# A change to a kernel

A Trainium2 kernel in raw Bass. Each change is traced through the code before it is run; then its result is given, and at the end why.

## The inputs

From the reference program:

~~~python
kernel_name = 'mk_flamingo_gated_d1_seqx_r4_0ad9af'
~~~

The reference program's inputs, by name, type and shape:

~~~text
x: float32 [64, 128, 256]
ctx_1024: float32 [64, 128, 256]
g_xattn: float32 [1]
g_ffn: float32 [1]
L0_xattn_Wq: float32 [256, 256]
L0_xattn_bq: float32 [256]
L0_xattn_Wk: float32 [256, 256]
L0_xattn_bk: float32 [256]
L0_xattn_Wv: float32 [256, 256]
L0_xattn_bv: float32 [256]
L0_xattn_Wo: float32 [256, 256]
L0_xattn_bo: float32 [256]
L0_ffn_router_w1: float32 [256, 128]
L0_ffn_router_w2: float32 [128, 16]
L0_ffn_w1: float32 [16, 256, 512]
L0_ffn_w2: float32 [16, 256, 512]
L0_ffn_w3: float32 [16, 512, 256]
~~~

## The kernel

This version passes the check below. Parts that the changes do not touch are left out, as marked.

~~~python
from contextlib import ExitStack
import concourse.bass as bass
from concourse import mybir
F32 = mybir.dt.float32
F16 = mybir.dt.float16
ALU = mybir.AluOpType
ACT = mybir.ActivationFunctionType
AX_X = mybir.AxisListType.X
P = 128
HEADS = 16
HD = 16
PAIRS = HEADS // 2
# ... lines 13 to 17 left out
W_UP = 64.0
ATT_UP = 16.0
Y_DOWN = 1.0 / 64
HI, LO = 0, 1
def need(engine, semaphore, value):
    if isinstance(value, int) and value <= 0:
        return
    engine.wait_ge(semaphore, value)
def three_pass(eng, out, stationary, moving, ks, first=True, last=True):
    todo = [(k, a, b) for k in ks for a, b in ((HI, HI), (HI, LO), (LO, HI))]
    for n, (k, a, b) in enumerate(todo):
        mm = eng.matmul(out, stationary(a, k), moving(b, k), start=(first and n == 0),
                        stop=(last and n == len(todo) - 1), skip_group_check=True)
    return mm
def attention_phase(nc, io, keep, dims):
    NB, D, E, RH = dims["NB"], dims["D"], dims["E"], dims["RH"]
    K = D // P
    ctx = ExitStack()
    with ctx:
        def sb(name, shape, dt=F32):
            return ctx.enter_context(nc.sbuf_tensor(name, shape, dt))
        def bank(name):
            return ctx.enter_context(nc.psum_tensor(name, [P, 512], F32))
        def sem(name):
# ... lines 42 to 48 stand in the diff
        rw1 = sb("rw1", [P, 2, K, RH], F16)
        rw2_raw = sb("rw2_raw", [P, E])
        rw2 = sb("rw2", [P, 2, E], F16)
# ... lines 52 to 61 left out
        x_in = sb("x_in", [P, 2, D])
        c_in = sb("c_in", [P, 2, D])
        x_res = sb("x_res", [P, 2, D])
        ln_st = sb("ln_st", [P, 2, 6])
        ln_mv = sb("ln_mv", [P, 2, 2])
        ln_ve = sb("ln_ve", [P, 2])
        ln_rs = sb("ln_rs", [P, 2])
        xn = sb("xn", [P, D])
        xT = sb("xT", [P, 2, 2 * K, P], F16)
        qk = sb("qk", [P, 2 * D])
        rot_a = sb("rot_a", [P, 2 * D])
        rot_b = sb("rot_b", [P, 2 * D])
        qkr = sb("qkr", [P, 2 * D])
        QS = sb("QS", [P, PAIRS, 3, 32], F16)
        KS = sb("KS", [P, PAIRS, 2, 3, 2, HD], F16)
        QT = sb("QT", [96, PAIRS, P], F16)
# ... lines 78 to 85 stand in the diff
        att = sb("att", [P, HEADS, HD])
        attT = sb("attT", [P, 2, K, P], F16)
        x1 = sb("x1", [P, 2, D])
        h32 = sb("h32", [P, D])
        hT = sb("hT", [P, 2, K, P], F16)
        r_e = sb("r_e", [P, P])
        r_d = sb("r_d", [P, P])
        r_r = sb("r_r", [P, P])
        r_a = sb("r_a", [P, P])
        aT = sb("aT", [P, 2, P], F16)
        L = sb("L", [P, NB, E])
# ... lines 97 to 115 left out
        S_ps = [bank("S0_ps"), bank("S1_ps")]
        PT_ps = [bank("PT0_ps"), bank("PT1_ps")]
        qk_bank = bank("qk_bank")
        small = bank("small_ps")
# ... lines 120 to 127 stand in the diff
        fill_b = qk_bank[:, :].bitcast(F16).rearrange("p (h s) -> p h s", s=P)
        s_const_in = sem("const_in")
        s_w_in = sem("w_in")
# ... lines 131 to 140 left out
        s_x_in_done = sem("x_in_done")
        s_c_in_done = sem("c_in_done")
        s_xr_in = sem("xr_in")
        s_ln1_stat = sem("ln1_stat")
        s_ln1_mv = sem("ln1_mv")
        s_ln1_ve = sem("ln1_ve")
        s_ln1_rstd = sem("ln1_rstd")
        s_xn_ready = sem("xn_ready")
        s_xT_ps = sem("xT_ps")
        s_xT_hi = sem("xT_hi")
        s_xT_lo = sem("xT_lo")
        s_qk_ps = sem("qk_ps")
        s_v_done_ps = sem("v_done_ps")
        s_qk_sb = sem("qk_sb")
        s_v_sb = sem("v_sb")
        s_v_hi = sem("v_hi")
        s_v_lo = sem("v_lo")
        s_rot_cos = sem("rot_cos")
        s_rot_sin = sem("rot_sin")
        s_rot = sem("rot")
        s_qk_hi = sem("qk_hi")
        s_qk_lo = sem("qk_lo")
# ... lines 163 to 170 stand in the diff
        s_p_lo = sem("p_lo")
        s_pv = sem("pv")
        s_recip_den = sem("recip_den")
        s_att_sb = sem("att_sb")
        s_att_T = sem("att_T")
        s_attT_hi = sem("attT_hi")
        s_attT_lo = sem("attT_lo")
        s_o_done = sem("o_done")
# ... lines 179 to 181 left out
        s_ln2_stat = sem("ln2_stat")
        s_ln2_mv = sem("ln2_mv")
        s_ln2_ve = sem("ln2_ve")
        s_ln2_rstd = sem("ln2_rstd")
        s_h_sb = sem("h_sb")
        s_h_hi = sem("h_hi")
        s_h_lo = sem("h_lo")
        s_hT_ps = sem("hT_ps")
        s_hT_hi = sem("hT_hi")
        s_hT_lo = sem("hT_lo")
        s_r1 = sem("r1")
        s_r_exp = sem("r_exp")
        s_r_one = sem("r_one")
        s_r_rec = sem("r_rec")
        s_r_act = sem("r_act")
        s_a_hi = sem("a_hi")
        s_a_lo = sem("a_lo")
        s_r2 = sem("r2")
        s_logit = sem("logit")
# ... lines 201 to 215 left out
        s_tk_res = sem("tk_res")
        s_tk_T2 = sem("tk_T2")
        s_tk_pos = sem("tk_pos")
# ... lines 219 to 225 stand in the diff
                step(t, t % 2)
            with eng.Fori(0, (LOOP_TO - LOOP_FROM + 1) // 2) as j:
                for k in range(2):
                    step(2 * j + (LOOP_FROM + k), (LOOP_FROM + k) % 2)
            for t in range(LOOP_TO + 1, LAST):
                step(t, t % 2)
        def has(n):
            return not isinstance(n, int) or 0 <= n < NB
        def upto(n):
            return min(n, NB) if isinstance(n, int) else n
        block = ctx.enter_context(nc.Block())
# ... lines 237 to 243 stand in the diff
            sp.dma_start(rw1_raw[:, :, :], io["rw1"].rearrange("(c p) h -> p c h", p=P)).then_inc(s_w_in, 16)
            sp.dma_start(rw2_raw[:, :], io["rw2"]).then_inc(s_w_in, 16)
            for i, b in enumerate((io["bq"], io["bk"])):
                sp.dma_start(bqk[:, i, :], b.partition_broadcast(P)).then_inc(s_w_in, 16)
            for i, b in enumerate((io["bv"], io["bo"])):
                sp.dma_start(bvo[:, i, :], b.partition_broadcast(P)).then_inc(s_w_in, 16)
# ... lines 250 to 263 stand in the diff
                    sp.dma_start(x_res[:, par, :], io["x"][t]).then_inc(s_xr_in, 16)
                if has(t - 2):
                    need(sp, s_x1_out, 16 * (t - 2))
                    sp.wait_ge(s_x1_done, t - 1)
                    sp.dma_start(io["out"][t - 2], x1[:, par, :]).then_inc(s_x1_out, 16)
            sp.dma_start(x_in[:, 0, :], io["x"][0]).then_inc(s_x_in_done, 16)
            sp.dma_start(c_in[:, 0, :], io["ctx"][0]).then_inc(s_c_in_done, 16)
            slots(sp, step)
            sp.wait_ge(s_x1_out, 16 * NB)
        @block.gpsimd
        def _(pool):
            pool.memset(KS[:, :, :, :, :, :], 0.0).then_inc(s_zero_set, 1)
            pool.memset(V[:, :, HI, :, HD:HD + 1], 1.0).then_inc(s_v_ones, 1)
            pool.memset(V[:, :, LO, :, HD:HD + 1], 0.0).then_inc(s_v_ones, 1)
# ... lines 278 to 282 left out
            def rstd(n, which, mv, ve, rs, used):
                pool.wait_ge(mv, n + 1)
                pool.tensor_tensor(ln_ve[:, which:which + 1], ln_mv[:, which, 1:2], eps[:, :],
                                   ALU.add).then_inc(ve, 1)
                pool.wait_ge(ve, n + 1)
# ... lines 288 to 293 stand in the diff
                    pool.wait_ge(s_xr_in, 16 * (n + 1))
                    pool.tensor_tensor(x_res[:, 1 - par, :], x_res[:, 1 - par, :], bo_g[:, :],
                                       ALU.add).then_inc(s_xrb, 1)
# ... lines 297 to 311 stand in the diff
            pe.wait_ge(s_const_in, CONST_IN)
            pe.wait_ge(s_w_in, W_IN)
            for w in range(4):
                dst = [*S_ps, *PT_ps][w]
                for k in range(K):
                    for c in range(K):
                        mm = pe.transpose(dst[:, (k * K + c) * P:(k * K + c + 1) * P],
                                          w_raw[:, w, c, k * P:(k + 1) * P], ident[:, :])
                mm.then_inc(s_wT_ps, 1)
# ... lines 321 to 324 left out
            def scores(n, c):
                g = 4 * n + c
                if c == 0:
                    pe.wait_ge(s_qkT_sb, 3 * (n + 1))
                need(pe, s_exp_done, g - 1)
                for u in range(2):
                    mm = pe.matmul(S_ps[c % 2][:, 2 * P * u:2 * P * (u + 1)], QT[:, 2 * c + u, :],
                                   KT[:, 4 * c + 2 * u:4 * c + 2 * u + 2, :], start=True, stop=True)
                mm.then_inc(s_scores, 1)
            def turn_p(n, c):
# ... lines 335 to 337 left out
                for h in range(4):
                    mm = pe.transpose(PT_ps[c % 2][:, h * P:(h + 1) * P], Pr[:, c % 2, h, :], ident[:, :])
                mm.then_inc(s_p_T, 1)
            def weigh_v(n, c, par):
                g = 4 * n + c
# ... lines 343 to 349 stand in the diff
                    mm = three_pass(pe, att_ps[:, h, :], lambda a, k: PT[:, c % 2, a, hh, :],
                                    lambda b, k: V[:, par, b, h, :], [0])
# ... lines 352 to 402 stand in the diff
                                      ident16[:, :])
# ... lines 404 to 451 stand in the diff
                pe.transpose(S_ps[0][:, 0:P], Lg[:, :], ident[:, :]).then_inc(s_tk_T, 1)
                pe.wait_ge(s_tk_res, 2 * (g + 1))
                pe.transpose(S_ps[1][:, 0:P], t_pos[:, :], ident[:, :])
                pe.transpose(S_ps[1][:, P:2 * P], t_wt[:, :], ident[:, :]).then_inc(s_tk_T2, 1)
# ... lines 456 to 458 left out
        def _(act):
            def high(out, in_, scale=1.0):
                return act.activation(out, in_, ACT.Copy, scale=scale)
            act.wait_ge(s_w_in, W_IN)
            act.activation(tanh_g[:, :], gates[:, :], ACT.Tanh).then_inc(s_tanh_done, 1)
            for w in range(4):
                act.wait_ge(s_wT_ps, w + 1)
                high(WT4[:, w, HI, :, :], [*S_ps, *PT_ps][w][:, :], W_UP).then_inc(s_wT_hi, 1)
            high(rw1[:, HI, :, :], rw1_raw[:, :, :], W_UP).then_inc(s_rw_hi, 1)
            high(rw2[:, HI, :], rw2_raw[:, :], W_UP).then_inc(s_rw_hi, 1)
            act.wait_ge(s_const_in, CONST_IN)
            high(ident16[:, :], ident[:, :]).then_inc(s_ident16_set, 1)
            act.wait_ge(s_zero_set, 4)
# ... lines 472 to 511 stand in the diff
                    need(act, s_qkT_ps, 3 * n)
                    q = qkr[:, 0:D].rearrange("p (a o c) -> p a o c", a=PAIRS, o=1)
                    k = qkr[:, D:2 * D].rearrange("p (a u c) -> p a u c", a=PAIRS, u=2)
                    high(QS[:, :, 0:3:2, :], q.broadcast_to([P, PAIRS, 2, 32]))
                    for u in range(2):
# ... lines 517 to 553 stand in the diff
                act.activation(t_e[:, :], S_ps[0][:, 0:P], ACT.Exp, bias=t_nm[:, :],
                               accum_out=t_sum[:, :]).then_inc(s_tk_exp, 1)
                act.wait_ge(s_tk_T2, g + 1)
                high(keep["POS"][:, g, :, :, :], S_ps[1][:, 0:P].rearrange(
                    "p (b q i) -> p q b i", b=GB, q=E // QE)).then_inc(s_tk_pos, 1)
                high(keep["WT"][:, g, :, :, :], S_ps[1][:, P:2 * P].rearrange(
                    "p (b q i) -> p q i b", b=GB, q=E // QE)).then_inc(s_tk_wt, 1)
        @block.vector
        def _(dve):
# ... lines 563 to 568 stand in the diff
                    WT4[:, w, HI, :, :], W_UP).then_inc(s_wT_lo, 1)
            dve.wait_ge(s_rw_hi, 2)
            low(rw1[:, LO, :, :], rw1_raw[:, :, :], rw1[:, HI, :, :], W_UP).then_inc(s_rw_lo, 1)
            low(rw2[:, LO, :], rw2_raw[:, :], rw2[:, HI, :], W_UP).then_inc(s_rw_lo, 1)
            dve.wait_ge(s_tanh_done, 1)
            dve.tensor_scalar(x_scale[:, :], tanh_g[:, 0:1], 1.0 / (W_UP * ATT_UP), None,
                              ALU.mult).then_inc(s_scales_set, 1)
            dve.tensor_scalar(w_scale[:, :], tanh_g[:, 1:2], 1.0 / Y_DOWN, None,
                              ALU.mult).then_inc(s_scales_set, 1)
            dve.tensor_scalar(bo_g[:, :], bvo[:, 1, :], tanh_g[:, 0:1], None,
# ... lines 579 to 593 stand in the diff
                dve.tensor_tensor(PT[:, c % 2, LO, :, :], PT_ps[c % 2][:, :].rearrange("p (h q) -> p h q", h=4),
# ... lines 595 to 602 stand in the diff
                dve.bn_aggr(ln_mv[:, which, :], ln_st[:, which, :]).then_inc(mv, 1)
            def norm_apply(out, in_, which):
# ... lines 605 to 626 stand in the diff
                    need(dve, s_rot_cos, n)
# ... lines 628 to 666 stand in the diff
                    dve.wait_ge(s_xrb, n + 1)
                    need(dve, s_x1_out, 16 * (n - 1))
# ... lines 669 to 738 stand in the diff
            ROUNDS = TOP // 8
            with dve.Fori(0, NB // GB) as g:
                dve.tensor_copy(Lg[:, :], L[:, :, :].rearrange("p (g b) e -> p g (b e)", b=GB)[:, g, :]).then_inc(s_tk_copy, 1)
                dve.wait_ge(s_tk_T, g + 1)
                dve.tensor_reduce(t_mx[:, :], S_ps[0][:, 0:P], AX_X, ALU.max).then_inc(s_tk_max, 1)
                dve.wait_ge(s_tk_max, g + 1)
                dve.tensor_scalar(t_nm[:, :], t_mx[:, :], -1.0, None, ALU.mult).then_inc(s_tk_neg, 1)
                dve.wait_ge(s_tk_exp, g + 1)
                dve.reciprocal(t_rs[:, :], t_sum[:, :]).then_inc(s_tk_rec, 1)
                dve.wait_ge(s_tk_rec, g + 1)
                dve.tensor_scalar(t_p[:, :], t_e[:, :], t_rs[:, 0:1], None, ALU.mult).then_inc(s_tk_p, 1)
                for r in range(ROUNDS):
                    src = t_p[:, :] if r == 0 else t_w[:, (r - 1) % 2, :]
# ... lines 752 to 756 left out
                    dve.max(t_m8[:, :], src).then_inc(s_tk_top, 1)
                    dve.wait_ge(s_tk_top, ROUNDS * g + r + 1)
                    tick()
                    dve.match_replace(t_w[:, r % 2, :], t_m8[:, :], src, -1.0).then_inc(s_tk_rest, 1)
# ... lines 761 to 764 left out
                dve.tensor_tensor_scan(t_cum[:, :], t_msk[:, :], zeros[:, :], 0.0, ALU.add,
                                       ALU.add).then_inc(s_tk_cum, 1)
                dve.scalar_tensor_tensor(out=t_pm[:, :], in0=t_p[:, :], scalar=1.0, in1=t_msk[:, :],
                                         op0=ALU.mult, op1=ALU.mult,
# ... lines 769 to 780 left out
def expert_phase(nc, io, keep, dims):
    NB, D, E, F = dims["NB"], dims["D"], dims["E"], dims["F"]
    K = D // P
# ... lines 784 to 788 left out
    ctx = ExitStack()
    with ctx:
        def sb(name, shape, dt=F32):
            return ctx.enter_context(nc.sbuf_tensor(name, shape, dt))
        def bank(name):
            return ctx.enter_context(nc.psum_tensor(name, [P, 512], F32))
        def sem(name):
            return ctx.enter_context(nc.semaphore(name))
# ... lines 797 to 804 left out
        X = sb("X", [P, 2, QE, 2, K, NT], F16)
# ... lines 806 to 814 left out
        S_ps = bank("Sc_ps")
# ... lines 816 to 827 left out
        s_v_ps = sem("v_ps")
# ... lines 829 to 997 left out
            def high(out, in_, scale=1.0):
                return act.activation(out, in_, ACT.Copy, scale=scale)
# ... lines 1000 to 1137 left out
        def _(pool):
            pool.memset(place[:, :, :, :, :], 0.0).then_inc(s_place_zero, 1)
            def step(unit, more):
                q, par, i = unit
                for f in range(FC):
                    n = 4 * lin(unit) + f
                    pool.wait_ge(s_u_hi, n + 1)
                    pool.tensor_tensor(U[:, i % 2, LO, f, :], u32[:, f % 2, :], U[:, i % 2, HI, f, :],
                                       ALU.subtract).then_inc(s_u_lo, 1)
            units(pool, step, lambda unit: None)
def flamingo_kernel(nc, io):
    NB, S, D = io["x"].shape
    E, _, F = io["w1"].shape
    dims = dict(NB=NB, D=D, E=E, F=F, RH=io["rw1"].shape[1])
    assert S == P and D == HEADS * HD and dims["RH"] == P and E * GB == P and NB % GB == 0
    with ExitStack() as ctx:
        keep = dict(
            H=ctx.enter_context(nc.sbuf_tensor("H", [P, NB, 2, D], F16)),
            POS=ctx.enter_context(nc.sbuf_tensor("POS", [P, NB // GB, E // QE, GB, QE], F16)),
            WT=ctx.enter_context(nc.sbuf_tensor("WT", [P, NB // GB, E // QE, QE, GB], F32)),
            iota=ctx.enter_context(nc.sbuf_tensor("iota", [P, TOP], F32)),
        )
        attention_phase(nc, io, keep, dims)
        expert_phase(nc, io, keep, dims)
_INS = {
    'x': 'x', 'ctx_1024': 'ctx', 'g_xattn': 'g_xattn', 'g_ffn': 'g_ffn',
# ... lines 1164 to 1167 left out
}
def _constants():
    import numpy as np
# ... lines 1171 to 1179 stand in the diff
    import numpy as _np
    import concourse.bacc as _bacc
    from concourse import mybir as _mybir
# ... lines 1183 to 1192 left out
    aps["out"] = nc.dram_tensor("out_0_dram", shape, _mybir.dt.float32, kind="ExternalOutput").ap()
# ... lines 1194 to 1196 left out
~~~

## The check

Each version is built for the chip and then run in the instruction-level simulator with its race detector on. The run must end, and the outputs must be finite and agree with the reference within bounds. A version can fail by a data race, a semaphore race, a deadlock, NaN or inf, wrong values, a read of memory that it has not written, or a refusal by the build. The simulator fills memory that was never written with NaN and refuses most reads of bytes that still belong to an earlier tile.

## Change 1, to the kernel above

~~~diff
--- before.py
+++ after.py
@@ -42,7 +42,7 @@
             return ctx.enter_context(nc.semaphore(name))
         ident = sb("ident", [P, P])
         ident16 = sb("ident16", [P, P], F16)
-        rope = sb("rope", [P, 2, HD])
+        rope = sb("rope", [P, 2, 2, HD])
         w_raw = sb("w_raw", [P, 4, K, D])
         WT4 = sb("WT4", [P, 4, 2, K, D], F16)
         rw1_raw = sb("rw1_raw", [P, K, RH])
@@ -78,8 +78,7 @@
         KT = sb("KT", [96, HEADS, P], F16)
         v32 = sb("v32", [P, D])
         V = sb("V", [P, 2, 2, HEADS, HD + 1], F16)
-        mx = sb("mx", [P, 2, 4])
-        nm = sb("nm", [P, 2, 4])
+        mn = sb("mn", [P, 2, 4])
         Pr = sb("Pr", [P, 2, 4, P])
         PT = sb("PT", [P, 2, 2, 4, P], F16)
         den = sb("den", [P, HEADS])
@@ -120,8 +119,8 @@
         vo_bank = bank("vo_bank")
         T_ps = bank("T_ps")
         att_ps = small[:, 0:HEADS * (HD + 1)].rearrange("p (h d) -> p h d", d=HD + 1)
-        r1_ps = small[:, 272:272 + P]
-        r2_ps = small[:, 400:400 + E]
+        r1_ps = qk_bank[:, 0:P]
+        r2_ps = qk_bank[:, P:P + E]
         v_ps = vo_bank[:, 0:D]
         o_ps = vo_bank[:, D:2 * D]
         fill_a = vo_bank[:, :].bitcast(F16).rearrange("p (h s) -> p h s", s=P)
@@ -163,8 +162,7 @@
         s_qkT_ps = sem("qkT_ps")
         s_qkT_sb = sem("qkT_sb")
         s_scores = sem("scores")
-        s_max_done = sem("max_done")
-        s_neg_max = sem("neg_max")
+        s_min_done = sem("min_done")
         s_exp_done = sem("exp_done")
         s_p_T = sem("p_T")
         s_p_hi = sem("p_hi")
@@ -219,7 +217,7 @@
         s_tk_wt = sem("tk_wt")
         CONST_IN = 16 * 3
         W_IN = 16 * 12
-        FIRST, LAST = -3, NB + 2
+        FIRST, LAST = -4, NB + 2
         LOOP_FROM, LOOP_TO = 3, NB - 6
         def slots(eng, step):
             for t in range(FIRST, LOOP_FROM):
@@ -237,7 +235,7 @@
         @block.sync
         def _(sp):
             sp.dma_start(ident[:, :], io["ident"]).then_inc(s_const_in, 16)
-            sp.dma_start(rope[:, :, :], io["rope"].rearrange("p (c j) -> p c j", c=2)).then_inc(s_const_in, 16)
+            sp.dma_start(rope[:, :, :, :], io["rope"].rearrange("p (c a j) -> p c a j", c=2, a=2)).then_inc(s_const_in, 16)
             sp.dma_start(keep["iota"][:, :], io["iota"]).then_inc(s_const_in, 16)
             for i, w in enumerate((io["Wq"], io["Wk"], io["Wv"], io["Wo"])):
                 sp.dma_start(w_raw[:, i, :, :], w.rearrange("(c p) d -> p c d", p=P)).then_inc(s_w_in, 16)
@@ -250,14 +248,14 @@
             for i, g in enumerate((io["g_xattn"], io["g_ffn"])):
                 sp.dma_start(gates[:, i:i + 1], g.partition_broadcast(P)).then_inc(s_w_in, 16)
             def step(t, par):
-                if has(t + 4):
-                    n = t + 4
+                if has(t + 5):
+                    n = t + 5
                     need(sp, s_xn_ready, n - 1)
                     sp.wait_ge(s_x_in_done, 16 * n)
-                    sp.dma_start(x_in[:, par, :], io["x"][n]).then_inc(s_x_in_done, 16)
+                    sp.dma_start(x_in[:, 1 - par, :], io["x"][n]).then_inc(s_x_in_done, 16)
                     need(sp, s_xT_ps, n - 1)
                     sp.wait_ge(s_c_in_done, 16 * n)
-                    sp.dma_start(c_in[:, par, :], io["ctx"][n]).then_inc(s_c_in_done, 16)
+                    sp.dma_start(c_in[:, 1 - par, :], io["ctx"][n]).then_inc(s_c_in_done, 16)
                 if has(t):
                     need(sp, s_x1_done, t - 1)
                     need(sp, s_xr_in, 16 * t)
@@ -288,6 +286,8 @@
                 need(pool, used, n)
                 pool.tensor_tensor(ln_rs[:, which:which + 1], ln_ve[:, which:which + 1],
                                    minus_half[:, :], ALU.pow).then_inc(rs, 1)
+            def split(a):
+                return a.rearrange("p (c h j) -> p c h j", c=2, j=HD)
             def step(t, par):
                 if has(t - 1):
                     n = t - 1
@@ -297,15 +297,34 @@
                 if has(t + 1):
                     n = t + 1
                     pool.wait_ge(s_qk_sb, n + 1)
-                    need(pool, s_rot, n)
                     pool.tensor_tensor(
-                        rot_a[:, :].rearrange("p (h j) -> p h j", j=HD),
-                        qk[:, :].rearrange("p (h j) -> p h j", j=HD),
-                        rope[:, 0:1, :].broadcast_to([P, 2 * HEADS, HD]), ALU.mult).then_inc(s_rot_cos, 1)
+                        split(rot_a[:, :]), split(qk[:, :]),
+                        rope[:, 0, :, :].unsqueeze(2).broadcast_to([P, 2, HEADS, HD]),
+                        ALU.mult).then_inc(s_rot_cos, 1)
+                    pool.wait_ge(s_rot_cos, n + 1)
+                    pool.wait_ge(s_rot_sin, n + 1)
+                    need(pool, s_qk_hi, n)
+                    pool.tensor_tensor(qkr[:, :], rot_a[:, :], rot_b[:, :], ALU.add).then_inc(s_rot, 1)
+                    pool.wait_ge(s_v_hi, n + 1)
+                    pool.tensor_tensor(V[:, 1 - par, LO, :, 0:HD],
+                                       v32[:, :].rearrange("p (h d) -> p h d", d=HD),
+                                       V[:, 1 - par, HI, :, 0:HD], ALU.subtract).then_inc(s_v_lo, 1)
+                    pool.wait_ge(s_qk_hi, n + 1)
+                    pool.tensor_tensor(QS[:, :, 1, :], qkr[:, 0:D].rearrange("p (a c) -> p a c", a=PAIRS),
+                                       QS[:, :, 0, :], ALU.subtract)
+                    k = qkr[:, D:2 * D].rearrange("p (a u c) -> p a u c", a=PAIRS, u=2)
+                    for u in range(2):
+                        a = pool.tensor_tensor(KS[:, :, u, 2, u, :], k[:, :, u, :], KS[:, :, u, 0, u, :],
+                                               ALU.subtract)
+                    a.then_inc(s_qk_lo, 1)
                 if has(t - 1):
                     rstd(t - 1, 1, s_ln2_mv, s_ln2_ve, s_ln2_rstd, s_h_sb)
-                if has(t + 3):
-                    rstd(t + 3, 0, s_ln1_mv, s_ln1_ve, s_ln1_rstd, s_xn_ready)
+                    n = t - 1
+                    pool.wait_ge(s_h_hi, n + 1)
+                    pool.tensor_tensor(keep["H"][:, n, LO, :], h32[:, :], keep["H"][:, n, HI, :],
+                                       ALU.subtract).then_inc(s_h_lo, 1)
+                if has(t + 4):
+                    rstd(t + 4, 0, s_ln1_mv, s_ln1_ve, s_ln1_rstd, s_xn_ready)
             slots(pool, step)
         @block.tensor
         def _(pe):
@@ -343,7 +362,6 @@
                 if c == 0:
                     pe.wait_ge(s_v_lo, n + 1)
                     need(pe, s_att_sb, n)
-                    need(pe, s_logit, n - 1)
                 pe.wait_ge(s_p_lo, g + 1)
                 for hh in range(4):
                     h = 4 * c + hh
@@ -352,51 +370,56 @@
                 mm.then_inc(s_pv, 1)
             def project(n):
                 pe.wait_ge(s_xT_lo, n + 1)
-                need(pe, s_qkT_sb, 3 * n)
+                need(pe, s_qkT_sb, 3 * n - 1)
                 three_pass(pe, qk_bank[:, 0:D], lambda a, k: xT[:, a, k, :],
                            lambda b, k: WT4[:, 0, b, k, :], range(K))
                 three_pass(pe, qk_bank[:, D:2 * D], lambda a, k: xT[:, a, K + k, :],
                            lambda b, k: WT4[:, 1, b, k, :], range(K)).then_inc(s_qk_ps, 1)
+                need(pe, s_qkT_sb, 3 * n)
                 three_pass(pe, v_ps, lambda a, k: xT[:, a, K + k, :],
                            lambda b, k: WT4[:, 2, b, k, :], range(K)).then_inc(s_v_done_ps, 1)
+            def turn_h(n):
+                pe.wait_ge(s_h_sb, n + 1)
+                need(pe, s_xT_lo, upto(n + 5))
+                for k in range(K):
+                    mm = pe.transpose(T_ps[:, k * P:(k + 1) * P], h32[:, k * P:(k + 1) * P], ident[:, :])
+                mm.then_inc(s_hT_ps, 1)
             def turn_att(n):
                 pe.wait_ge(s_att_sb, n + 1)
                 need(pe, s_hT_lo, n)
+                need(pe, s_xT_lo, upto(n + 4))
                 for k in range(K):
                     mm = pe.transpose(T_ps[:, k * P:(k + 1) * P], att[:, 8 * k:8 * k + 8, :], ident[:, :])
                 mm.then_inc(s_att_T, 1)
-            def project_out(n):
-                pe.wait_ge(s_attT_lo, n + 1)
-                pe.wait_ge(s_qkT_sb, 3 * upto(n + 2))
-                pe.wait_ge(s_v_sb, upto(n + 3))
-                three_pass(pe, o_ps, lambda a, k: attT[:, a, k, :],
-                           lambda b, k: WT4[:, 3, b, k, :], range(K)).then_inc(s_o_done, 1)
             def turn_x(n, par):
                 pe.wait_ge(s_xn_ready, n + 1)
                 pe.wait_ge(s_c_in_done, 16 * (n + 1))
-                need(pe, s_attT_lo, n - 2)
+                need(pe, s_xT_lo, n)
+                need(pe, s_attT_lo, n - 3)
+                need(pe, s_hT_lo, n - 4)
                 for k in range(K):
                     pe.transpose(T_ps[:, k * P:(k + 1) * P], xn[:, k * P:(k + 1) * P], ident[:, :])
                 for k in range(K):
                     mm = pe.transpose(T_ps[:, (K + k) * P:(K + k + 1) * P],
                                       c_in[:, par, k * P:(k + 1) * P], ident[:, :])
                 mm.then_inc(s_xT_ps, 1)
-            def turn_h(n):
-                pe.wait_ge(s_h_sb, n + 1)
-                pe.wait_ge(s_xT_lo, upto(n + 4))
-                for k in range(K):
-                    mm = pe.transpose(T_ps[:, k * P:(k + 1) * P], h32[:, k * P:(k + 1) * P], ident[:, :])
-                mm.then_inc(s_hT_ps, 1)
-            def turn_qk(n):
+            def project_out(n):
+                pe.wait_ge(s_attT_lo, n + 1)
+                pe.wait_ge(s_v_sb, upto(n + 3))
+                three_pass(pe, o_ps, lambda a, k: attT[:, a, k, :],
+                           lambda b, k: WT4[:, 3, b, k, :], range(K)).then_inc(s_o_done, 1)
+            def turn_q_k0(n):
                 pe.wait_ge(s_qk_lo, n + 1)
                 pe.wait_ge(s_v_sb, n + 1)
                 need(pe, s_x1_done, n - 1)
                 for p in range(PAIRS):
                     mm = pe.transpose(fill_a[0:96, p, :], QS[:, p, :, :], ident16[:, :])
                 mm.then_inc(s_qkT_ps, 1)
+                need(pe, s_logit, n - 2)
                 for h in range(HEADS // 2):
                     mm = pe.transpose(fill_b[0:96, h, :], KS[:, h // 2, h % 2, :, :, :], ident16[:, :])
                 mm.then_inc(s_qkT_ps, 1)
+            def turn_k1(n):
                 pe.wait_ge(s_qkT_sb, 3 * n + 1)
                 for h in range(HEADS // 2, HEADS):
                     mm = pe.transpose(fill_a[0:96, h - HEADS // 2, :], KS[:, h // 2, h % 2, :, :, :],
@@ -404,48 +427,50 @@
                 mm.then_inc(s_qkT_ps, 1)
             def route_1(n):
                 pe.wait_ge(s_hT_lo, n + 1)
+                pe.wait_ge(s_qk_sb, upto(n + 4))
                 three_pass(pe, r1_ps, lambda a, k: rw1[:, a, k, :],
                            lambda b, k: hT[:, b, k, :], range(K)).then_inc(s_r1, 1)
             def route_2(n):
                 pe.wait_ge(s_a_lo, n + 1)
-                pe.wait_ge(s_att_sb, upto(n + 2))
                 three_pass(pe, r2_ps, lambda a, k: aT[:, a, :],
                            lambda b, k: rw2[:, b, :], [0]).then_inc(s_r2, 1)
             def step(t, par):
                 if has(t):
                     scores(t, 0)
                     scores(t, 1)
-                if has(t + 1):
-                    project(t + 1)
                 if has(t - 2):
-                    route_2(t - 2)
+                    turn_h(t - 2)
                 if has(t):
                     turn_p(t, 0)
                     scores(t, 2)
                 if has(t - 1):
                     turn_att(t - 1)
+                if has(t - 2):
+                    route_1(t - 2)
                 if has(t):
                     turn_p(t, 1)
                     scores(t, 3)
                     weigh_v(t, 0, par)
                 if has(t - 1):
                     project_out(t - 1)
+                if has(t - 2):
+                    route_2(t - 2)
                 if has(t):
                     turn_p(t, 2)
                     weigh_v(t, 1, par)
-                if has(t + 2):
-                    turn_x(t + 2, par)
+                if has(t + 1):
+                    turn_q_k0(t + 1)
+                if has(t + 3):
+                    turn_x(t + 3, 1 - par)
                 if has(t):
                     turn_p(t, 3)
                     weigh_v(t, 2, par)
-                if has(t - 1):
-                    turn_h(t - 1)
                 if has(t + 1):
-                    turn_qk(t + 1)
+                    turn_k1(t + 1)
                 if has(t):
                     weigh_v(t, 3, par)
-                if has(t - 1):
-                    route_1(t - 1)
+                if has(t + 2):
+                    project(t + 2)
             slots(pe, step)
             with pe.Fori(0, NB // GB) as g:
                 pe.wait_ge(s_tk_copy, g + 1)
@@ -472,40 +497,57 @@
             act.wait_ge(s_v_ones, 2)
             def exps(n, c):
                 g = 4 * n + c
-                act.wait_ge(s_neg_max, g + 1)
+                act.wait_ge(s_min_done, g + 1)
                 need(act, s_p_T, g - 1)
                 for h in range(4):
                     a = act.activation(Pr[:, c % 2, h, :], S_ps[c % 2][:, h * P:(h + 1) * P], ACT.Exp,
-                                       bias=nm[:, c % 2, h:h + 1], scale=HD ** -0.5)
+                                       bias=mn[:, c % 2, h:h + 1], scale=-1.0)
                 a.then_inc(s_exp_done, 1)
             def p_high(n, c):
                 g = 4 * n + c
                 act.wait_ge(s_p_T, g + 1)
                 need(act, s_pv, g - 1)
                 high(PT[:, c % 2, HI, :, :], PT_ps[c % 2][:, :]).then_inc(s_p_hi, 1)
+            def turned_high(n, i):
+                dst, src = ((QT[:, :, :], fill_a), (KT[:, 0:8, :], fill_b), (KT[:, 8:16, :], fill_a))[i]
+                act.wait_ge(s_qkT_ps, 3 * n + i + 1)
+                need(act, s_scores, 4 * n)
+                high(dst, src[0:96, :, :]).then_inc(s_qkT_sb, 1)
             def step(t, par):
                 if has(t):
                     exps(t, 0)
+                if has(t - 2):
+                    n = t - 2
+                    act.wait_ge(s_hT_ps, n + 1)
+                    need(act, s_r1, n)
+                    high(hT[:, HI, :, :], T_ps[:, 0:D]).then_inc(s_hT_hi, 1)
+                if has(t):
                     exps(t, 1)
-                if has(t):
                     p_high(t, 0)
                 if has(t - 1):
                     n = t - 1
                     act.wait_ge(s_att_T, n + 1)
                     need(act, s_o_done, n)
                     high(attT[:, HI, :, :], T_ps[:, 0:D], ATT_UP).then_inc(s_attT_hi, 1)
-                if has(t):
-                    exps(t, 2)
-                    p_high(t, 1)
                 if has(t + 1):
                     n = t + 1
                     act.wait_ge(s_v_sb, n + 1)
                     need(act, s_pv, 4 * (n - 1))
                     high(V[:, 1 - par, HI, :, 0:HD],
                          v32[:, :].rearrange("p (h d) -> p h d", d=HD)).then_inc(s_v_hi, 1)
-                if has(t):
-                    exps(t, 3)
-                    p_high(t, 2)
+                if has(t - 2):
+                    n = t - 2
+                    act.wait_ge(s_r1, n + 1)
+                    need(act, s_r_one, n)
+                    act.activation(r_e[:, :], r1_ps, ACT.Exp, scale=-1.0 / W_UP).then_inc(s_r_exp, 1)
+                if has(t):
+                    exps(t, 2)
+                    p_high(t, 1)
+                if has(t - 2):
+                    n = t - 2
+                    act.wait_ge(s_r_act, n + 1)
+                    need(act, s_r2, n)
+                    high(aT[:, HI, :], r_a[:, :]).then_inc(s_a_hi, 1)
                 if has(t + 1):
                     n = t + 1
                     act.wait_ge(s_rot, n + 1)
@@ -517,37 +559,25 @@
                         a = high(KS[:, :, u, 0:2, u, :],
                                  k[:, :, u:u + 1, :].broadcast_to([P, PAIRS, 2, HD]))
                     a.then_inc(s_qk_hi, 1)
-                if has(t + 2):
-                    n = t + 2
-                    act.wait_ge(s_xT_ps, n + 1)
-                    need(act, s_v_done_ps, n)
-                    high(xT[:, HI, :, :], T_ps[:, :]).then_inc(s_xT_hi, 1)
+                if has(t):
+                    exps(t, 3)
+                    p_high(t, 2)
                 if has(t - 1):
                     n = t - 1
                     act.wait_ge(s_h_sb, n + 1)
                     high(keep["H"][:, n, HI, :], h32[:, :]).then_inc(s_h_hi, 1)
+                if has(t + 1):
+                    turned_high(t + 1, 0)
+                    turned_high(t + 1, 1)
+                if has(t + 3):
+                    n = t + 3
+                    act.wait_ge(s_xT_ps, n + 1)
+                    need(act, s_v_done_ps, n)
+                    high(xT[:, HI, :, :], T_ps[:, :]).then_inc(s_xT_hi, 1)
                 if has(t):
                     p_high(t, 3)
-                if has(t - 1):
-                    n = t - 1
-                    act.wait_ge(s_hT_ps, n + 1)
-                    need(act, s_r1, n)
-                    high(hT[:, HI, :, :], T_ps[:, 0:D]).then_inc(s_hT_hi, 1)
                 if has(t + 1):
-                    n = t + 1
-                    need(act, s_scores, 4 * n)
-                    for i, (dst, src) in enumerate(((QT[:, :, :], fill_a), (KT[:, 0:8, :], fill_b),
-                                                    (KT[:, 8:16, :], fill_a))):
-                        act.wait_ge(s_qkT_ps, 3 * n + i + 1)
-                        high(dst, src[0:96, :, :]).then_inc(s_qkT_sb, 1)
-                if has(t - 1):
-                    n = t - 1
-                    act.wait_ge(s_r1, n + 1)
-                    need(act, s_r_one, n)
-                    act.activation(r_e[:, :], r1_ps, ACT.Exp, scale=-1.0 / W_UP).then_inc(s_r_exp, 1)
-                    act.wait_ge(s_r_act, n + 1)
-                    need(act, s_r2, n)
-                    high(aT[:, HI, :], r_a[:, :]).then_inc(s_a_hi, 1)
+                    turned_high(t + 1, 2)
             slots(act, step)
             with act.Fori(0, NB // GB) as g:
                 act.wait_ge(s_tk_neg, g + 1)
@@ -563,6 +593,8 @@
             def low(out, in_, hi, scale=1.0):
                 return dve.scalar_tensor_tensor(out=out, in0=in_, scalar=scale, in1=hi,
                                                 op0=ALU.mult, op1=ALU.subtract)
+            def halves(a):
+                return a[:, :].rearrange("p (c h t j) -> p c h t j", c=2, t=2, j=HD // 2)
             for w in range(4):
                 dve.wait_ge(s_wT_hi, w + 1)
                 low(WT4[:, w, LO, :, :], [*S_ps, *PT_ps][w][:, :].rearrange("p (k e) -> p k e", k=K),
@@ -579,15 +611,12 @@
                               ALU.mult).then_inc(s_scales_set, 1)
             dve.wait_ge(s_scales_set, 3)
             dve.wait_ge(s_const_in, CONST_IN)
-            def maxima(n, c):
+            def minima(n, c):
                 g = 4 * n + c
                 dve.wait_ge(s_scores, g + 1)
-                dve.tensor_reduce(mx[:, c % 2, :], S_ps[c % 2][:, :].rearrange("p (h k) -> p h k", h=4),
-                                  AX_X, ALU.max).then_inc(s_max_done, 1)
-                dve.wait_ge(s_max_done, g + 1)
                 need(dve, s_exp_done, g - 1)
-                dve.tensor_scalar(nm[:, c % 2, :], mx[:, c % 2, :], -(HD ** -0.5), None,
-                                  ALU.mult).then_inc(s_neg_max, 1)
+                dve.tensor_reduce(mn[:, c % 2, :], S_ps[c % 2][:, :].rearrange("p (h k) -> p h k", h=4),
+                                  AX_X, ALU.min).then_inc(s_min_done, 1)
             def p_low(n, c):
                 g = 4 * n + c
                 dve.wait_ge(s_p_hi, g + 1)
@@ -595,8 +624,9 @@
                                   PT[:, c % 2, HI, :, :], ALU.subtract).then_inc(s_p_lo, 1)
             def tick():
                 dve.memset(spare[:, :], 0.0)
-            def norm_stats(n, which, in_, stat, mv, used):
+            def norm_stats(n, which, in_, stat):
                 dve.bn_stats(ln_st[:, which, :], in_).then_inc(stat, 1)
+            def norm_moments(n, which, stat, mv, used):
                 need(dve, used, n)
                 dve.wait_ge(stat, n + 1)
                 tick()
@@ -605,22 +635,21 @@
                 return dve.tensor_scalar(out, in_, ln_mv[:, which, 0:1], ln_rs[:, which:which + 1],
                                          ALU.subtract, ALU.mult)
             def step(t, par):
+                if has(t):
+                    minima(t, 0)
                 if has(t - 1):
                     n = t - 1
                     dve.wait_ge(s_pv, 4 * (n + 1))
                     dve.reciprocal(den[:, :], att_ps[:, :, HD]).then_inc(s_recip_den, 1)
+                if has(t):
+                    minima(t, 1)
+                if has(t - 1):
+                    n = t - 1
                     dve.wait_ge(s_recip_den, n + 1)
                     need(dve, s_att_T, n)
                     dve.tensor_tensor(att[:, :, :], att_ps[:, :, 0:HD],
                                       den[:, :].unsqueeze(2).broadcast_to([P, HEADS, HD]),
                                       ALU.mult).then_inc(s_att_sb, 1)
-                if has(t):
-                    maxima(t, 0)
-                    maxima(t, 1)
-                if has(t - 2):
-                    n = t - 2
-                    dve.wait_ge(s_r2, n + 1)
-                    dve.tensor_scalar(L[:, n, :], r2_ps, 1.0 / W_UP, None, ALU.mult).then_inc(s_logit, 1)
                 if has(t + 1):
                     n = t + 1
                     dve.wait_ge(s_qk_ps, n + 1)
@@ -628,39 +657,44 @@
                     dve.scalar_tensor_tensor(out=qk[:, :], in0=qk_bank[:, :], scalar=1.0 / W_UP,
                                              in1=bqk[:, :, :].rearrange("p a d -> p (a d)"), op0=ALU.mult,
                                              op1=ALU.add).then_inc(s_qk_sb, 1)
-                if has(t):
-                    p_low(t, 0)
+                if has(t - 2):
+                    n = t - 2
+                    dve.wait_ge(s_hT_hi, n + 1)
+                    dve.tensor_tensor(hT[:, LO, :, :], T_ps[:, 0:D].rearrange("p (k q) -> p k q", k=K),
+                                      hT[:, HI, :, :], ALU.subtract).then_inc(s_hT_lo, 1)
                 if has(t + 1):
                     n = t + 1
                     dve.wait_ge(s_v_done_ps, n + 1)
-                    need(dve, s_v_hi, n)
+                    need(dve, s_v_lo, n)
                     dve.scalar_tensor_tensor(out=v32[:, :], in0=v_ps, scalar=1.0 / W_UP, in1=bvo[:, 0, :],
                                              op0=ALU.mult, op1=ALU.add).then_inc(s_v_sb, 1)
                     dve.wait_ge(s_qk_sb, n + 1)
-                    swapped = qk[:, :].rearrange("p (h t j) -> p h t j", t=2, j=HD // 2)
-                    b4 = rot_b[:, :].rearrange("p (h t j) -> p h t j", t=2, j=HD // 2)
+                    need(dve, s_rot, n)
                     for half in range(2):
                         a = dve.tensor_tensor(
-                            b4[:, :, half, :], swapped[:, :, 1 - half, :],
-                            rope[:, 1:2, half * 8:half * 8 + 8].broadcast_to([P, 2 * HEADS, 8]), ALU.mult)
+                            halves(rot_b)[:, :, :, half, :], halves(qk)[:, :, :, 1 - half, :],
+                            rope[:, 1, :, half * 8:half * 8 + 8].unsqueeze(2).broadcast_to([P, 2, HEADS, 8]),
+                            ALU.mult)
                     a.then_inc(s_rot_sin, 1)
                 if has(t):
-                    maxima(t, 2)
+                    p_low(t, 0)
                 if has(t - 1):
                     n = t - 1
                     dve.wait_ge(s_attT_hi, n + 1)
                     low(attT[:, LO, :, :], T_ps[:, 0:D].rearrange("p (k q) -> p k q", k=K),
                         attT[:, HI, :, :], ATT_UP).then_inc(s_attT_lo, 1)
                 if has(t):
+                    minima(t, 2)
+                if has(t - 2):
+                    n = t - 2
+                    dve.wait_ge(s_r_exp, n + 1)
+                    dve.tensor_scalar(r_d[:, :], r_e[:, :], 1.0, None, ALU.add).then_inc(s_r_one, 1)
+                if has(t):
                     p_low(t, 1)
-                if has(t + 1):
-                    n = t + 1
-                    dve.wait_ge(s_v_hi, n + 1)
-                    dve.tensor_tensor(V[:, 1 - par, LO, :, 0:HD],
-                                      v32[:, :].rearrange("p (h d) -> p h d", d=HD),
-                                      V[:, 1 - par, HI, :, 0:HD], ALU.subtract).then_inc(s_v_lo, 1)
-                if has(t):
-                    maxima(t, 3)
+                if has(t - 2):
+                    n = t - 2
+                    dve.wait_ge(s_r_one, n + 1)
+                    dve.reciprocal(r_r[:, :], r_d[:, :]).then_inc(s_r_rec, 1)
                 if has(t - 1):
                     n = t - 1
                     dve.wait_ge(s_o_done, n + 1)
@@ -669,70 +703,54 @@
                     dve.scalar_tensor_tensor(out=x1[:, 1 - par, :], in0=o_ps, scalar=x_scale[:, 0:1],
                                              in1=x_res[:, 1 - par, :], op0=ALU.mult,
                                              op1=ALU.add).then_inc(s_x1_done, 1)
+                if has(t - 2):
+                    n = t - 2
+                    dve.wait_ge(s_r_rec, n + 1)
+                    need(dve, s_a_lo, n)
+                    dve.scalar_tensor_tensor(out=r_a[:, :], in0=r1_ps, scalar=1.0 / W_UP, in1=r_r[:, :],
+                                             op0=ALU.mult, op1=ALU.mult).then_inc(s_r_act, 1)
+                if has(t - 1):
+                    n = t - 1
                     dve.wait_ge(s_x1_done, n + 1)
-                    norm_stats(n, 1, x1[:, 1 - par, :], s_ln2_stat, s_ln2_mv, s_ln2_rstd)
-                if has(t + 1):
-                    n = t + 1
-                    dve.wait_ge(s_rot_cos, n + 1)
-                    dve.wait_ge(s_rot_sin, n + 1)
-                    need(dve, s_qk_lo, n)
-                    dve.tensor_tensor(qkr[:, :], rot_a[:, :], rot_b[:, :], ALU.add).then_inc(s_rot, 1)
+                    norm_stats(n, 1, x1[:, 1 - par, :], s_ln2_stat)
+                if has(t):
+                    minima(t, 3)
+                if has(t - 1):
+                    norm_moments(t - 1, 1, s_ln2_stat, s_ln2_mv, s_ln2_rstd)
+                if has(t - 2):
+                    n = t - 2
+                    dve.wait_ge(s_a_hi, n + 1)
+                    dve.tensor_tensor(aT[:, LO, :], r_a[:, :], aT[:, HI, :], ALU.subtract).then_inc(s_a_lo, 1)
+                if has(t + 4):
+                    n = t + 4
+                    dve.wait_ge(s_x_in_done, 16 * (n + 1))
+                    norm_stats(n, 0, x_in[:, par, :], s_ln1_stat)
                 if has(t):
                     p_low(t, 2)
+                if has(t - 2):
+                    n = t - 2
+                    dve.wait_ge(s_r2, n + 1)
+                    dve.tensor_scalar(L[:, n, :], r2_ps, 1.0 / W_UP, None, ALU.mult).then_inc(s_logit, 1)
+                if has(t + 4):
+                    norm_moments(t + 4, 0, s_ln1_stat, s_ln1_mv, s_ln1_rstd)
                 if has(t - 1):
                     n = t - 1
                     dve.wait_ge(s_ln2_rstd, n + 1)
                     need(dve, s_hT_ps, n)
-                    need(dve, s_h_hi, n)
+                    need(dve, s_h_lo, n)
                     norm_apply(h32[:, :], x1[:, 1 - par, :], 1).then_inc(s_h_sb, 1)
-                if has(t + 1):
-                    n = t + 1
-                    dve.wait_ge(s_qk_hi, n + 1)
-                    dve.tensor_tensor(QS[:, :, 1, :], qkr[:, 0:D].rearrange("p (a c) -> p a c", a=PAIRS),
-                                      QS[:, :, 0, :], ALU.subtract)
-                    k = qkr[:, D:2 * D].rearrange("p (a u c) -> p a u c", a=PAIRS, u=2)
-                    for u in range(2):
-                        a = dve.tensor_tensor(KS[:, :, u, 2, u, :], k[:, :, u, :], KS[:, :, u, 0, u, :],
-                                              ALU.subtract)
-                    a.then_inc(s_qk_lo, 1)
-                if has(t + 2):
-                    n = t + 2
+                if has(t + 3):
+                    n = t + 3
                     dve.wait_ge(s_xT_hi, n + 1)
                     dve.tensor_tensor(xT[:, LO, :, :], T_ps[:, :].rearrange("p (k q) -> p k q", q=P),
                                       xT[:, HI, :, :], ALU.subtract).then_inc(s_xT_lo, 1)
-                if has(t - 1):
-                    n = t - 1
-                    dve.wait_ge(s_h_hi, n + 1)
-                    dve.tensor_tensor(keep["H"][:, n, LO, :], h32[:, :], keep["H"][:, n, HI, :],
-                                      ALU.subtract).then_inc(s_h_lo, 1)
-                if has(t + 3):
-                    n = t + 3
-                    dve.wait_ge(s_x_in_done, 16 * (n + 1))
-                    norm_stats(n, 0, x_in[:, 1 - par, :], s_ln1_stat, s_ln1_mv, s_ln1_rstd)
                 if has(t):
                     p_low(t, 3)
-                if has(t - 1):
-                    n = t - 1
-                    dve.wait_ge(s_hT_hi, n + 1)
-                    dve.tensor_tensor(hT[:, LO, :, :], T_ps[:, 0:D].rearrange("p (k q) -> p k q", k=K),
-                                      hT[:, HI, :, :], ALU.subtract).then_inc(s_hT_lo, 1)
-                if has(t + 3):
-                    n = t + 3
+                if has(t + 4):
+                    n = t + 4
                     dve.wait_ge(s_ln1_rstd, n + 1)
                     need(dve, s_xT_ps, n)
-                    norm_apply(xn[:, :], x_in[:, 1 - par, :], 0).then_inc(s_xn_ready, 1)
-                if has(t - 1):
-                    n = t - 1
-                    dve.wait_ge(s_r_exp, n + 1)
-                    dve.tensor_scalar(r_d[:, :], r_e[:, :], 1.0, None, ALU.add).then_inc(s_r_one, 1)
-                    dve.wait_ge(s_r_one, n + 1)
-                    dve.reciprocal(r_r[:, :], r_d[:, :]).then_inc(s_r_rec, 1)
-                    dve.wait_ge(s_r_rec, n + 1)
-                    need(dve, s_a_lo, n)
-                    dve.scalar_tensor_tensor(out=r_a[:, :], in0=r1_ps, scalar=1.0 / W_UP, in1=r_r[:, :],
-                                             op0=ALU.mult, op1=ALU.mult).then_inc(s_r_act, 1)
-                    dve.wait_ge(s_a_hi, n + 1)
-                    dve.tensor_tensor(aT[:, LO, :], r_a[:, :], aT[:, HI, :], ALU.subtract).then_inc(s_a_lo, 1)
+                    norm_apply(xn[:, :], x_in[:, par, :], 0).then_inc(s_xn_ready, 1)
             slots(dve, step)
             dve.wait_ge(s_logit, NB)
             dve.wait_ge(s_zero_set, 4)
@@ -1171,9 +1189,12 @@
     inv_freq = (1.0 / 10000.0 ** (np.arange(0, HD, 2, dtype=np.float32) / HD)).astype(np.float32)
     freqs = np.arange(P, dtype=np.float32)[:, None] * inv_freq[None, :]
     cos, sin = np.cos(freqs), np.sin(freqs)
+    q_scale = np.float32(-HD ** -0.5)
+    table = np.concatenate([np.concatenate([a * q_scale, a], axis=1) for a in (
+        np.concatenate([cos, cos], axis=1), np.concatenate([-sin, sin], axis=1))], axis=1)
     return {
         'ident': np.eye(P, dtype=np.float32),
-        'rope': np.concatenate([cos, cos, -sin, sin], axis=1).astype(np.float32),
+        'rope': table.astype(np.float32),
         'iota': np.tile(np.arange(1, TOP + 1, dtype=np.float32), (P, 1)),
     }
 def kernel(**inputs):
~~~

### Trace

1. The diff, hunk by hunk:
   - `rope` grows to [P,2,2,HD].
   - `mx` and `nm` become `mn`, with one semaphore, `s_min_done`.
   - `r1_ps` and `r2_ps` move from `small` to `qk_bank`, which also holds `fill_b`.
   - `FIRST` goes from -3 to -4.
   - SP loads x and ctx tile t+5 into slot 1-par.
   - Pool takes over the rotation sum and the low halves of V, QS, KS and H. Its ln1 rstd handles tile t+4.
   - PE drops the logit wait in `weigh_v`. It splits `turn_qk`, moves `turn_x` to t+3, moves `project` to t+2 at the end of the step, and moves `turn_h` and `route_1` to t-2.
   - ACT gets `turned_high` and a new order, with the high half of xT at t+3.
   - DVE gets `minima`, split norm functions and a new order, with xT low at t+3 and ln1 at t+4.
   - The host rope table holds q columns scaled by -HD**-0.5.

2. Values: is the sign right? The q half of the table is multiplied by -0.25, so `S_ps` holds -0.25 q·k. The minimum is then minus the maximum of the true score. `exps` uses `bias=mn`, `scale=-1.0`, giving exp(true - max). The host order is c, then a (q, k), then j, and matches `"p (c a j)"`. This closes.

3. Slots: SP at t=-4 has par 0 and loads n=1 into slot 1. At t=-3 it loads n=2 into slot 0, behind xn_ready 1 and xT_ps 1. DVE reads tile t+4 at `par`, and `turn_x(t+3, 1-par)` reads c_in of the same parity as its tile. In the loop t is at most NB-6, so t+5 stays at NB-1 or below. Closed.

4. `qk_bank` holds the qk sums, `fill_b`, r1 and r2. Can route_1(t-2) meet a DVE read of qk(t+1)? It waits for `s_qk_sb` at upto(t+2), which is that read. Can `fill_b` of t+1 meet the read of r2(t-2)? `need(pe, s_logit, n - 2)` asks for t-1, which includes it. project(t+2) asks for qkT_sb 3(t+2)-1, so `fill_b` of t+1 has been read. In the tail, scores(NB-1, 0) asks for 3·NB. route_1(n) waits for hT_lo(n), which DVE issues after L(n-1). The Trainium skill calls the VectorE queue strict FIFO, so that read comes first. No bank meeting appears here.

5. `T_ps`: turn_h(t-2) asks for xT_lo t+3. turn_att(t-1) asks for hT_lo t-1 and xT_lo t+3. turn_x(t+3) asks for xT_lo t+3, attT_lo t and hT_lo t-1. Each is the last earlier user, so this holds.

6. Pool operands include `qk`, `rot_a`, `rot_b`, `qkr`, `v32`, `V`, `QS`, `KS`, `h32` and H, and all are in SBUF. The Trainium skill says GpSimd cannot reach PSUM, and none of these is there. The reuse of v32 is guarded by `need(dve, s_v_lo, n)`, h32 by s_h_lo, and rot_b by s_rot. The RAW on `rot_a` has `pool.wait_ge(s_rot_cos, n + 1)`. Legal and ordered.

7. `xT` is one buffer, [P, 2, 2K, P], with no slot dimension. Before the change ACT wrote xT(t+2) after project(t+1), which stood early in PE step t. Now ACT in step t has n = t+3 and runs `act.wait_ge(s_xT_ps, n + 1)` and `need(act, s_v_done_ps, n)`. The second asks for t+3 increments. These come from project(0) to project(t+2), and project(t+2) is now the last call in PE step t. Can PE get there while ACT stands at this wait?

8. First trips:
   - t=-3: turn_x(0) runs, ACT has n=0 and the need is skipped. xT_lo reaches 1.
   - t=-2: turn_x(1) runs, then PE project(0). It waits for xT_lo 1, which is met. Its needs on qkT_sb are -1 and 0, both skipped. v_done becomes 1. ACT with n=1 needs v_done 1 and passes, and xT_lo becomes 2.
   - t=-1, PE: turn_q_k0(0), turn_x(2), turn_k1(0), project(1).
   - t=-1, ACT: v_hi(0), qk_hi(0), turned_high(0,0), turned_high(0,1), xT_hi(2), turned_high(0,2).

9. Step t=-1 in detail. turn_q_k0(0) waits for qk_lo 1 and v_sb 1, which DVE, ACT and Pool supply earlier in the step. qkT_ps goes to 2. ACT copies both parts, so `s_qkT_sb` = 2. turn_k1(0) asks for 1 and passes, making qkT_ps 3. ACT reaches xT_hi(2): s_xT_ps 3 is met, then it stops at s_v_done_ps ≥ 2, with the value at 1. PE enters project(1): xT_lo 2 is met and `3 * n - 1` = 2 is met, so the q and k products run. Then `need(pe, s_qkT_sb, 3 * n)` asks for 3.

10. Who raises s_qkT_sb from 2 to 3? Only `turned_high(t + 1, 2)` with t=-1, the last ACT call of the step, behind the stopped xT_hi(2). Who raises s_v_done_ps from 1 to 2? Only the v product of project(1), behind the stopped PE wait. ACT takes its instructions in order, and PE's wait stands ahead of the v matmuls in its stream. Neither wait can be met. DVE stops as well, at xT_hi 3.

11. Could `has` or `need` remove one side? Both values are positive integers (2 and 3). The last calls in the kernel require NB above 8 for `LOOP_TO` and the static steps to make sense, so tiles 1 and 2 exist. No printed line increments either semaphore elsewhere. A middle step would close the same ring another way: `weigh_v(t, 3)` before project(t+2) needs p_lo 4t+4, and ACT's p_high(t,3) stands after xT_hi(t+3).

12. Weighing: steps 2 to 6 leave no earlier fault. The ring of steps 9 and 10 depends on no timing and is met in the prologue before any scores are made. The forecast is that the run stops with PE waiting on s_qkT_sb ≥ 3 and ACT on s_v_done_ps ≥ 2.

Verdict before the run: it deadlocks (chance of passing: 3 in 100).

### Result

The version deadlocked.

~~~text
DeadlockException: Deadlock detected!
simulate(): machine quiescent with 54 timeline(s) still parked — deadlock:
  core 0 I-2466: parked on SemWait { wait: SyncWait { sync_type: semaphore, id: 124, ant_name: Some("v_done_ps"), wait_mode: sem_ge_imm, wait_value: Some(2), wait_reg: None }, receive_overhead_ns: 8 }
  core 0 I-278: parked on SemWait { wait: SyncWait { sync_type: semaphore, id: 125, ant_name: Some("qk_sb"), wait_mode: sem_ge_imm, wait_value: Some(2), wait_reg: None }, receive_overhead_ns: 35 }
  core 0 I-3299: parked on SemWait { wait: SyncWait { sync_type: semaphore, id: 121, ant_name: Some("xT_hi"), wait_mode: sem_ge_imm, wait_value: Some(3), wait_reg: None }, receive_overhead_ns: 7 }
[cut]
~~~

## Trying a fix

Steps 9 and 10 found this fault: "v_done_ps" 2 is ACT's wait before xT_hi(2), and "xT_hi" 3 is DVE's wait behind it. ACT must pass p_high(t, 3) and turned_high(t + 1, 2) before that wait, and DVE p_low(t, 3), which also cuts step 11's ring.

~~~diff
--- before.py
+++ after.py
@@ -570,4 +570,8 @@
                     turned_high(t + 1, 0)
                     turned_high(t + 1, 1)
+                if has(t):
+                    p_high(t, 3)
+                if has(t + 1):
+                    turned_high(t + 1, 2)
                 if has(t + 3):
                     n = t + 3
@@ -575,8 +579,4 @@
                     need(act, s_v_done_ps, n)
                     high(xT[:, HI, :, :], T_ps[:, :]).then_inc(s_xT_hi, 1)
-                if has(t):
-                    p_high(t, 3)
-                if has(t + 1):
-                    turned_high(t + 1, 2)
             slots(act, step)
             with act.Fori(0, NB // GB) as g:
@@ -740,4 +740,6 @@
                     need(dve, s_h_lo, n)
                     norm_apply(h32[:, :], x1[:, 1 - par, :], 1).then_inc(s_h_sb, 1)
+                if has(t):
+                    p_low(t, 3)
                 if has(t + 3):
                     n = t + 3
@@ -745,6 +747,4 @@
                     dve.tensor_tensor(xT[:, LO, :, :], T_ps[:, :].rearrange("p (k q) -> p k q", q=P),
                                       xT[:, HI, :, :], ALU.subtract).then_inc(s_xT_lo, 1)
-                if has(t):
-                    p_low(t, 3)
                 if has(t + 4):
                     n = t + 4
~~~

PE can finish weigh_v(t, 3) and project(t + 2) before ACT needs its v_done_ps count. Then xT_hi(t + 3) and xT_lo(t + 3) follow, and PE asks for that xT_lo only in step t + 1. No buffer, count or semaphore changes, and xT keeps its guard. The remaining risk is a race or wrong value later in the run that the early stop hid; the bank and buffer guards, traced again, show none. Chance of passing: 85 in 100.

The patched version passed the check.

The run bears out that the order was the fault. At t=-1 `has(t)` is false, so there only the move of `turned_high(t + 1, 2)` breaks the ring of steps 9 and 10; the moves of `p_high(t, 3)` and `p_low(t, 3)` answer step 11's ring. The patched version was not run on a chip. The patch cures the ring. "ACT must pass" is too strong: a second slot in xT, with ACT's wait one tile earlier, could also break it. In both orders `need(act, s_v_done_ps, n)` keeps the write of tile t+3's xT behind `project(t + 2)`. The two moves were not tested apart.

## Why change 1 failed

The deciding rule is in-order issue on each engine: a wait cannot be met by an increment that stands behind another wait of the same ring. Before the change `project(t + 1)` stood early in PE's step, and the transposed copies it asked for belonged to ACT's previous step.

The Trainium skill calls ScalarE's queue strict FIFO and lets TensorE pull only LDWEIGHTS ahead, so a chip would hang too (not run).

The trace in hindsight. The forecast was right. Steps 9 and 10 decided it, and the printed parks agree with them. PE's own wait on `s_qkT_sb` is not among the printed lines and follows from the code. Step 11's "NB above 8" is more than the ring needs: the inputs give NB = 64. The ring needs only that tiles 1 and 2 exist. Step 5 leaves out the tail: once `turn_x` has ended, the last earlier user of `T_ps` before `turn_h(t - 2)` is `turn_att(t - 2)`. The wait for `s_h_sb` covers it, because DVE issues that increment after the `attT_lo` of the same tile, so step 5's conclusion stands. The patched version's pass agrees with steps 2 to 6 finding no other fault. The middle-step ring of step 11 follows from the code but was never reached in the failing run.

To carry over. When a call is moved in a software pipeline, recount the waits around it, in the first trips and in a middle step, and check that the increment each one asks for does not depend, through any chain of engines, on a later instruction of the waiting engine.
